# A change to a kernel

A Trainium2 kernel in raw Bass. Each change is traced through the code before it is run; then its result is given, and at the end why.

## The inputs

From the reference program:

~~~python
kernel_name = 'mk_conv_preact_d4_conv_nchw2048_r2_3e54d6'
~~~

The reference program's inputs, by name, type and shape:

~~~text
x: float32 [4, 1024, 32, 32]
L0_conv_cfc_w: float32 [1024, 3]
L0_conv_bn_w: float32 [1024]
L0_conv_bn_b: float32 [1024]
L1_conv_cfc_w: float32 [1024, 3]
L1_conv_bn_w: float32 [1024]
L1_conv_bn_b: float32 [1024]
L2_conv_cfc_w: float32 [1024, 3]
L2_conv_bn_w: float32 [1024]
L2_conv_bn_b: float32 [1024]
L3_conv_conv_w: float32 [1024, 1024, 1, 9]
L3_conv_conv_b: float32 [1024]
L3_conv_prelu_a: float32 []
~~~

## The kernel

This version passes the check below. Parts that the changes do not touch are left out, as marked.

~~~python
import concourse.bass as bass
from concourse import mybir
from contextlib import ExitStack
import itertools
def gated_norm_and_column_scan_kernel(nc, x_cols, w_t, gate_params, conv_bias, prelu_slope, out_cols):
    fp32 = mybir.dt.float32
    fp32r = mybir.dt.float32r
    bf16 = mybir.dt.bfloat16
    fp16 = mybir.dt.float16
    i32 = mybir.dt.int32
    ALU = mybir.AluOpType
    ACT = mybir.ActivationFunctionType
    AX = mybir.AxisListType
    P, CT, COLS, NH = x_cols.shape
    N = 4
    H = NH // N
    C = CT * P
    PIX = H * COLS
    LAYERS = gate_params.shape[1]
    GROUP = C // 32
    NSTAT = 3
    MEDIAN_RANK = C * NSTAT // 2 - 1
    GN_EPS = 1e-5
    FIRST_PULL, FIRST_SPAN = 0.703952253, 2.38924456
    THIRD = 0.375
    BN_DIV = 1.0 / (1.0 + 1e-5) ** 0.5
    HALF = C // 2
    STEPS = 2 * (COLS - 1)
    SEARCH_LO, SEARCH_WIDTH = -149 / 256, 2.0
    MARKS = 8
    SHARES = P // (N * MARKS)
    ROUNDS = 8
    STEP = [SEARCH_WIDTH / MARKS ** (k + 1) for k in range(ROUNDS)]
    MARKED = N * MARKS
    TERMS = MARKED + 2
    VALUES = NSTAT * CT
    EACH = VALUES // SHARES // 2 * P
    COUNT_LIMIT = 2 * MEDIAN_RANK + 0.5 - SHARES * EACH
    BIG = 1e30
    COPY_COL = COLS - 4
    WARM_UPS = 16
    ctx = ExitStack()
    with ctx:
        def sb(name, shape, dt=fp32):
            return ctx.enter_context(nc.sbuf_tensor(name, shape, dt))
        def pb(name, shape, dt=fp32):
            return ctx.enter_context(nc.psum_tensor(name, shape, dt))
        def sem(name):
            return ctx.enter_context(nc.semaphore(name))
        x_sb = sb("x_sb", [P, CT, COLS, NH])
        pairing = ExitStack()
        pairs = pairing.enter_context(nc.sbuf_tensor("pairs", [P, 4 * C + P], fp32))
# ... lines 53 to 55 left out
        w_raw = landing.enter_context(nc.sbuf_tensor("w_raw", [P, CT, C], fp32))
# ... lines 57 to 59 left out
        ident = sb("ident", [P, P])
        a_scale = sb("a_scale", [P, N, CT])
        a_shift = sb("a_shift", [P, N, CT])
        g_scale = sb("g_scale", [P, N, CT])
        g_shift = sb("g_shift", [P, N, CT])
# ... lines 65 to 69 left out
        def tmp(name, shape, dt=fp32):
            return scratch.enter_context(nc.sbuf_tensor(name, shape, dt))
# ... lines 72 to 76 left out
        cent = tmp("cent", [P, 1 + NSTAT, N, CT])
        grown = tmp("grown", [P, 2, N, CT])
        unit = tmp("unit", [P, N, NSTAT, CT])
        tall = tmp("tall", [P, N, NSTAT, CT])
        cube = tmp("cube", [P, N, NSTAT + 1, CT])
        below_flags = tmp("below_flags", [P, EACH], mybir.dt.uint8)
        params = tmp("params", [P, LAYERS, NSTAT + 2, CT])
        group_ones = tmp("group_ones", [P, P])
        ones_bf = tmp("ones_bf", [P, P], bf16)
        ones = tmp("ones", [P, P])
        eights = tmp("eights", [P, P // MARKS])
        places = tmp("places", [P, P // MARKS])
        own = tmp("own", [P, 2 * N])
        cells = tmp("cells", [P, 2 * MARKED])
        cell_once = tmp("cell_once", [P, TERMS], fp16)
        cell_twice = tmp("cell_twice", [P, TERMS], fp16)
        last_once = tmp("last_once", [P, 2, N, MARKS + 1], fp16)
        last_twice = tmp("last_twice", [P, 2, N, MARKS + 1], fp16)
        next_rank = tmp("next_rank", [P, 2, N, MARKS + 1], bf16)
        last_moves = tmp("last_moves", [P, 2, N, MARKS + 1])
        floors = tmp("floors", [P, 2, N])
        lo_by_image = tmp("lo_by_image", [P, N])
        below = tmp("below", [P, ROUNDS], fp16)
        balance = tmp("balance", [P, ROUNDS], fp16)
        spread = tmp("spread", [P, 2, N, VALUES])
        tops = tmp("tops", [P, 2 * N])
        middle = tmp("middle", [2 * N, 1])
        fold = tmp("fold", [2 * N, N])
        rstd = tmp("rstd", [P, 2, N, CT])
        var = tmp("var", [P, 2, N, CT])
        t1 = tmp("t1", [P, 2, N, CT])
        t2 = tmp("t2", [P, 2, N, CT])
        gate = tmp("gate", [P, N, CT])
        grow = tmp("grow", [P, N, CT])
        pull = tmp("pull", [P, N, CT])
        scaled = tmp("scaled", [P, N, CT])
        pulled = tmp("pulled", [P, N, CT])
        scratch.close()
        s_hi = sb("s_hi", [P, CT, NH], fp32r)
# ... lines 116 to 120 left out
        ps_values = spreading.enter_context(nc.psum_tensor("ps_values", [P, 2 * 512], fp32))
        spreading.close()
        ps_prods = pb("ps_prods", [P, 2 * HALF])
        ps_prod = [ps_prods[:, c * HALF:(c + 1) * HALF] for c in range(2)]
        ps_turns = pb("ps_turns", [P, 2 * 512])
        ps_turn = [ps_turns[:, r * 512:(r + 1) * 512] for r in range(2)]
        ps_below = pb("ps_below", [P, 2 * 512])
        ps_group = pb("ps_group", [P, 512])
        ps_pair = ps_group[:, 0:2 * N * CT]
        ps_means = ps_group[:, N * CT:2 * N * CT]
        ps_cells = [ps_group[:, 128 + 64 * r:128 + 64 * r + TERMS] for r in range(2)]
        ps_last = ps_group[:, 256:256 + 2 * N * (MARKS + 1)]
        ps_second = pb("ps_second", [P, 512])
        ps_var = ps_second[:, 0:N * CT]
        ps_mid = ps_second[:, 64:64 + P]
        ps_med = ps_second[:, 256:256 + N]
        ps_lows = ps_second[:, 384:384 + N]
        ps_warm = ps_below[:, 0:512]
        x_loaded = [[sem(f"x_loaded{ct}_{b}") for b in range(2)] for ct in range(CT)]
        act_summed = sem("act_summed")
# ... lines 141 to 152 left out
        dve_link = sem("dve_link")
        means_asked = sem("means_asked")
        means_given = sem("means_given")
        vars_asked = sem("vars_asked")
        vars_given = sem("vars_given")
        consts_ready = sem("consts_ready")
        unit_ready = sem("unit_ready")
        dve_copied = sem("dve_copied")
        act_copied = sem("act_copied")
        pool_copied = sem("pool_copied")
        x_back = sem("x_back")
        spread_low = sem("spread_low")
        spread_high = sem("spread_high")
        thr_ready = sem("thr_ready")
        lows_given = sem("lows_given")
        lo_ready = sem("lo_ready")
        act_counted = sem("act_counted")
        dve_counted = sem("dve_counted")
        cells_counted = sem("cells_counted")
        floors_ready = sem("floors_ready")
        tops_ready = sem("tops_ready")
        tops_turned = sem("tops_turned")
# ... lines 175 to 201 left out
        W_THIRDS = 3 * CT
        MASKS = 4
        CONSTS = 11 + 2 * (ROUNDS - 1)
        def w_third(tile, q):
            return tile[:, q // 3, q % 3 * C // 3:(q % 3 + 1) * C // 3]
        def over_rows(v, cts=CT):
            return v[:, :, :].rearrange("p n c -> p c n").unsqueeze(3).broadcast_to([P, cts, N, H])
        def column(w, ct0=0, cts=CT):
            return x_sb[:, ct0:ct0 + cts, bass.ds(w, 1), :].rearrange("p c w m -> p c (w m)")
        def by_image(col):
            return col.rearrange("p c (n h) -> p c n h", n=N)
        waste = [t[:, :].rearrange("p (w h) -> p w h", w=COLS) for t in (ps_prods, ps_turns)]
        def vector_images(ct):
            return N if ct == CT - 1 else 0
        SUMMED = range(1, CT - 1)
# ... lines 217 to 220 left out
        def copies(k):
            pair = x_sb[:, k, COPY_COL:COPY_COL + 2, :].rearrange("p w m -> p (w m)")
            each = unit[:, :, k, :].rearrange("p n c -> p c n").unsqueeze(3).broadcast_to([P, CT, N, MARKS])
            return pair.rearrange("p (c n j) -> p c n j", n=N, j=MARKS), each
        def copied(t):
            return x_sb[:, t // 2, COPY_COL + t % 2, :]
        moves = stage[:, HALF:HALF + ROUNDS * TERMS].rearrange("p (k t) -> p k t", k=ROUNDS)
# ... lines 228 to 233 left out
        def _(sp):
            for ct in range(CT):
                for b in range(2):
                    cols = slice(b * COLS // 2, (b + 1) * COLS // 2)
                    sp.dma_start(x_sb[:, ct, cols, :], x_cols[:, ct, cols, :]).then_inc(x_loaded[ct][b], 16)
            for ct in range(CT):
                sp.dma_start(w_raw[:, ct, :], w_t[:, ct, :]).then_inc(w_loaded[ct], 16)
            sp.wait_ge(spread_high, LAYERS)
            sp.dma_start(x_sb[:, :, COPY_COL:COLS, :], x_cols[:, :, COPY_COL:COLS, :]).then_inc(x_back, 16)
            sp.wait_ge(state_ready, 4)
            sp.dma_start(stage_col, x_cols[:, :, COLS - 1, :]).then_inc(x_again, 16)
            with sp.Fori(0, COLS - 2) as b:
                w = COLS - 1 - b
                sp.compute_val(w)
                sp.wait_ge(out_ready, b + 1)
                sp.dma_start(stage_col, x_cols[:, :, bass.ds(w - 1, 1), :].rearrange("p c w m -> p c (w m)"))\
                    .then_inc(x_again, 16)
                sp.dma_start(out_cols[bass.ds(w, 1)].rearrange("w p (c m) -> p c (w m)", c=CT), column(w))\
                    .then_inc(out_stored, 16)
            sp.wait_ge(out_ready, COLS - 1)
            sp.dma_start(out_cols[1].rearrange("p (c m) -> p c m", c=CT), column(1)).then_inc(out_stored, 16)
            for q in range(4):
                pair = slice(2 * q, 2 * q + 2)
                sp.wait_ge(column_added, (STEPS - 1) * 4 + q + 5)
                sp.dma_start(out_cols[0].rearrange("p (c m) -> p c m", c=CT)[:, pair, :], column(0, 2 * q, 2))\
                    .then_inc(out_stored, 16)
            sp.wait_ge(out_stored, (COLS + 3) * 16)
        @block.gpsimd
        def _(pool):
            pool.memset(ident[:, :], 0.0).then_inc(masks_started, 1)
            pool.memset(group_ones[:, :], 1.0 / GROUP).then_inc(masks_started, 1)
            pool.memset(ones_bf[:, :], 1.0).then_inc(masks_ready, 1)
            pool.memset(ones[:, :], 1.0).then_inc(masks_ready, 1)
            pool.wait_ge(masks_started, 2)
            pool.affine_select(out=ident[:, :], in_=ident[:, :], compare_op=ALU.not_equal, fill=1.0,
                               base=0, pattern=[[-1, P]], channel_multiplier=1).then_inc(masks_ready, 1)
            quads = P // GROUP
            by_group = group_ones[:, :].rearrange("p (q c) -> p q c", q=quads)
# ... lines 272 to 281 left out
            pool.affine_select(out=eights[:, :], in_=eights[:, :], compare_op=ALU.is_ge, fill=0.0,
                               base=0, pattern=[[-MARKS, P // MARKS]], channel_multiplier=1).then_inc(masks_started, 1)
            pool.iota(places[:, :], [[-MARKS, P // MARKS]], base=1, channel_multiplier=1,
                      allow_small_or_imprecise_dtypes=True).then_inc(masks_started, 1)
            pool.wait_ge(masks_started, 6)
            pool.affine_select(out=eights[:, :], in_=eights[:, :], compare_op=ALU.is_ge, fill=0.0,
# ... lines 288 to 303 left out
            for t in (cell_once, cell_twice):
                pool.memset(t[:, MARKED:TERMS], 0.0).then_inc(consts_ready, 1)
            for t in (last_once, last_twice, next_rank):
                pool.memset(t[:, :, :, :], 0.0).then_inc(masks_started, 1)
            pool.memset(last_moves[:, :, :, :], STEP[-1]).then_inc(consts_ready, 1)
            pool.wait_ge(masks_started, started + 5)
            by_mark = cells[:, 0:MARKED].rearrange("p (n j) -> p n j", n=N)
            for t, weight in ((cell_once, 1.0), (cell_twice, 2.0)):
                pool.tensor_scalar(t[:, 0:MARKED], cells[:, 0:MARKED], weight, 0.0, ALU.mult, ALU.add)\
                    .then_inc(consts_ready, 1)
            for t, weight in ((last_once, 1.0), (last_twice, 2.0)):
                for u in range(2):
                    pool.tensor_scalar(t[:, u, :, 0:MARKS], by_mark, weight, 0.0, ALU.mult, ALU.add)\
                        .then_inc(consts_ready, 1)
            pool.memset(next_rank[:, 1, :, 0:MARKS], -2.0 / P).then_inc(consts_ready, 1)
            pool.tensor_scalar(moves[:, 0, MARKED:MARKED + 1], places[:, 0:1], STEP[0], SEARCH_LO, ALU.mult, ALU.add)\
                .then_inc(consts_ready, 1)
            for k in range(ROUNDS - 1):
                pool.tensor_scalar(moves[:, k, 0:MARKED].rearrange("p (n j) -> p n j", n=N),
                                   own[:, 0:N].unsqueeze(2).broadcast_to([P, N, MARKS]), STEP[k], 0.0,
                                   ALU.mult, ALU.add).then_inc(consts_ready, 1)
                pool.tensor_scalar(moves[:, k, MARKED + 1:TERMS], places[:, 0:1], STEP[k + 1] - STEP[k], 0.0,
                                   ALU.mult, ALU.add).then_inc(consts_ready, 1)
            firsts = ident[:, 0:MARKED].rearrange("p (n j) -> p n j", n=N)[:, :, 0]
            pool.tensor_scalar(ident_mean, ident[:, :], 1.0 / PIX, 0.0, ALU.mult, ALU.add).then_inc(scale_ready, 1)
            for ct in SUMMED:
                for b in range(2):
                    pool.wait_ge(x_loaded[ct][b], 16)
                    if ct - SUMMED[0] >= 2:
                        pool.wait_ge(pairs_read, 2 * (ct - SUMMED[0] - 2) + b + 1)
# ... lines 334 to 338 left out
            pool.tensor_scalar(neg_slope[:, :], slope[:, :], -1.0, 0.0, ALU.mult, ALU.add).then_inc(folded, 1)
            for layer in range(LAYERS):
                pool.tensor_scalar(params[:, layer, NSTAT, :], params[:, layer, NSTAT, :], BN_DIV, 0.0,
                                   ALU.mult, ALU.add).then_inc(folded, 1)
                pool.wait_ge(folded, 2 * layer + 3)
                pool.tensor_tensor(params[:, layer, 0:NSTAT, :], params[:, layer, 0:NSTAT, :],
                                   params[:, layer, NSTAT, :].unsqueeze(1).broadcast_to([P, NSTAT, CT]),
                                   ALU.mult).then_inc(folded, 1)
            pool.wait_ge(consts_ready, CONSTS)
            w_thirds = iter(range(W_THIRDS))
            def split_low():
                for q in itertools.islice(w_thirds, 1):
                    pool.wait_ge(w_hi_done, q // 3 + 1)
                    pool.tensor_tensor(w_third(w_lo, q), w_third(w_raw, q), w_third(w_hi, q).bitcast(fp32), ALU.subtract)\
                        .then_inc(w_lo_done, 1)
            for layer in range(LAYERS):
                pool.wait_ge(unit_ready, 2 * layer + 2)
                pool.tensor_copy(*copies(2)).then_inc(pool_copied, 1)
                pool.wait_ge(spread_high, layer + 1)
                split_low()
                for k in range(1, ROUNDS):
                    pool.wait_ge(thr_ready, layer * (ROUNDS - 1) + k)
                    if k == ROUNDS - 1:
                        pool.tensor_scalar(lo_by_image[:, :], firsts, moves[:, k, MARKED:MARKED + 1], 0.0,
                                           ALU.mult, ALU.add).then_inc(lo_ready, 1)
                    split_low()
        @block.scalar
        def _(act):
            act.dma_start(params[:, :, :, :], gate_params).then_inc(params_loaded, 16)
            act.dma_start(bias[:, :], conv_bias).then_inc(params_loaded, 16)
            act.dma_start(slope[:, :], prelu_slope.partition_broadcast(P)).then_inc(params_loaded, 16)
            act.wait_ge(masks_ready, 2)
            act.activation(ps_prods[0:2 * N, 0:1], ones[0:2 * N, 0:1], ACT.Sigmoid).then_inc(act_summed, 1)
            passes = 1
            def plane_sum(plane, func, out, **affine):
                nonlocal passes
                if passes >= 2:
                    act.wait_ge(act_summed, passes - 1)
                act.activation(waste[passes % 2][:, 0:plane.shape[1], :], plane, func,
                               accum_out=out, **affine).then_inc(act_summed, 1)
                passes += 1
            def plane_of(n, ct):
                return x_sb[:, ct, :, n * H:(n + 1) * H]
            for ct in range(CT - 1):
                for b in range(2):
# ... lines 384 to 398 left out
            def split_high(count):
                for ct in itertools.islice(w_tiles, count):
                    act.wait_ge(w_loaded[ct], 16)
                    act.activation(w_hi[:, ct, :], w_raw[:, ct, :], ACT.Copy).then_inc(w_hi_done, 1)
            def count_signs(layer, k):
                with nc.allow_low_precision(reason="whole numbers up to 384 are exact in float16"):
                    act.activation(act_signs, ps_halves[0], ACT.Sign, bias=moves[:, k, MARKED:MARKED + 1], scale=-1.0,
                                   accum_out=balance[:, k:k + 1]).then_inc(act_counted, 1)
            split_high(3)
            act.wait_ge(consts_ready, CONSTS)
            for layer in range(LAYERS):
                act.wait_ge(unit_ready, 2 * layer + 1)
                act.activation(*copies(1), ACT.Copy).then_inc(act_copied, 1)
                act.wait_ge(spread_low, layer + 1)
                if layer > 0:
                    act.wait_ge(act_counted, layer * ROUNDS)
                count_signs(layer, 0)
                for k in range(1, ROUNDS):
                    act.wait_ge(thr_ready, layer * (ROUNDS - 1) + k)
                    act.wait_ge(act_counted, layer * ROUNDS + k)
                    count_signs(layer, k)
                act.wait_ge(logits_ready, layer + 1)
# ... lines 421 to 424 left out
            def copy_raw(i, c, r, bank=None):
                half = slice(r * 256, r * 256 + 256)
                act.wait_ge(column_added, i * 4 + (2 * c + r + 3))
                act.activation(act_buf[:, half], ps_prod[c if bank is None else bank][:, half], ACT.Copy)                    .then_inc(raw_copied, 1)
            def biased_sides(i, c, r):
                act.wait_ge(transposed, i * 4 + (2 * c + r + 1))
# ... lines 431 to 460 left out
        def _(pe):
            pe.wait_ge(masks_ready, MASKS)
            pe.wait_ge(consts_ready, CONSTS)
            def keep_warm(count, bank):
                for _ in range(count):
                    pe.matmul(bank[:, :], ones_bf[:, :], ones_bf[:, :].unsqueeze(1).broadcast_to([P, 4, P]), start=True, stop=True)
# ... lines 467 to 479 left out
            keep_warm(11, ps_warm)
            flat = "p n c -> p (n c)"
            for layer in range(LAYERS + 1):
                pe.wait_ge(means_asked, layer + 1)
                if layer == 0:
                    pe.matmul(ps_means, group_ones[:, :], cent[:, 1, :, :].rearrange(flat), start=True, stop=True)\
                        .then_inc(means_given, 1)
                    keep_warm(2, ps_warm)
                    pe.wait_ge(vars_asked, 1)
                    pe.matmul(ps_var, group_ones[:, :], cent[:, 0, :, :].rearrange(flat), start=True, stop=True)\
                        .then_inc(vars_given, 1)
                else:
                    pe.matmul(ps_pair, group_ones[:, :], grown[:, :, :, :].rearrange("p a n c -> p (a n c)"),
                              start=True, stop=True).then_inc(means_given, 1)
                if layer == LAYERS:
                    break
                if layer > 0:
                    keep_warm(6, ps_warm)
                keep_warm(8, ps_warm)
                for t in range(2 * NSTAT):
# ... lines 500 to 503 left out
                    elif t == 4:
                        pe.wait_ge(pool_copied, layer + 1)
                    last = pe.transpose(ps_halves[t // NSTAT][:, t % NSTAT * P:(t % NSTAT + 1) * P], copied(t), ident[:, :])
                    if t == NSTAT - 1:
                        last.then_inc(spread_low, 1)
                last.then_inc(spread_high, 1)
                def over_lanes(counts, k):
                    return counts[:, k:k + 1].broadcast_to([P, P])
                for k in range(ROUNDS - 1):
                    keep_warm(2, ps_warm)
                    pe.wait_ge(act_counted, layer * ROUNDS + k + 1)
                    pe.matmul(ps_cells[k % 2], over_lanes(balance, k), cell_once[:, :], start=True, stop=False)
                    pe.wait_ge(dve_counted, layer * ROUNDS + k + 1)
                    pe.matmul(ps_cells[k % 2], over_lanes(below, k), cell_twice[:, :], start=False, stop=True)\
                        .then_inc(cells_counted, 1)
                k = ROUNDS - 1
                pe.wait_ge(lo_ready, layer + 1)
                pe.matmul(ps_lows, ones[:, :], lo_by_image[:, :], start=True, stop=True).then_inc(lows_given, 1)
                both = "p u n j -> p (u n j)"
                pe.matmul(ps_last, ones_bf[:, :], next_rank[:, :, :, :].rearrange(both), start=True, stop=False)
                pe.wait_ge(act_counted, layer * ROUNDS + k + 1)
                pe.matmul(ps_last, over_lanes(balance, k), last_once[:, :, :, :].rearrange(both), start=False, stop=False)
                pe.wait_ge(dve_counted, layer * ROUNDS + k + 1)
                pe.matmul(ps_last, over_lanes(below, k), last_twice[:, :, :, :].rearrange(both), start=False, stop=True)\
                    .then_inc(floors_ready, 1)
                keep_warm(2, ps_warm)
                pe.wait_ge(tops_ready, layer + 1)
                pe.matmul(ps_mid[0:2 * N, 0:P], tops[:, :], ident[:, :], start=True, stop=True)\
                    .then_inc(tops_turned, 1)
                keep_warm(1, ps_warm)
                pe.wait_ge(median_ready, layer + 1)
                pe.matmul(ps_med, middle[:, 0:1].broadcast_to([2 * N, P]), fold[:, :], start=True, stop=True)\
                    .then_inc(median_spread, 1)
                keep_warm(5, ps_warm)
            pe.wait_ge(w_lo_done, W_THIRDS)
            for _ in range(WARM_UPS):
                pe.matmul(ps_warm, w_hi[:, 0, 0:P], w_hi[:, 0, 0:HALF], start=True, stop=True)
            def unit_products(c, k, between=None, part=None, low=None):
                cols = slice(0, HALF) if part is None else slice(part * 256, part * 256 + 256)
                out = ps_prod[0 if part else c][:, cols]
                w_cols = slice(c * HALF + cols.start, c * HALF + cols.stop)
                pe.matmul(out, s_hi[:, k, :], w_hi[:, k, w_cols], start=(k == 0), stop=False)
                if between:
                    between()
                pe.matmul(out, s_hi[:, k, :], w_lo[:, k, w_cols], start=False, stop=False)
                if low:
                    low()
                return pe.matmul(out, s_lo[:, k, :], w_hi[:, k, w_cols],
                                 start=False, stop=(k == CT - 1))
            def turn(r, copies):
                pe.wait_ge(raw_copied, copies)
                for j in range(2):
                    q = 2 * r + j
                    last = pe.transpose(ps_turn[r][:, j * P:(j + 1) * P], act_buf[:, q * P:(q + 1) * P], ident[:, :])
                last.then_inc(transposed, 1)
# ... lines 559 to 641 left out
        def _(dve):
            links = [0]
            def mark(ins):
                links[0] += 1
                ins.then_inc(dve_link, 1)
                return links[0]
            def after(count):
                dve.wait_ge(dve_link, count)
            def link(ins):
                after(mark(ins))
            def rsqrt_seed(out, a):
                return dve.tensor_scalar(out.bitcast(i32), a.bitcast(i32), -0.5, float(0x5F1FFFF9), ALU.mult, ALU.add)
            def rsqrt_steps(out, a, u, v):
                link(dve.scalar_tensor_tensor(v, u, -THIRD * FIRST_PULL, a, ALU.mult, ALU.mult))
                link(dve.scalar_tensor_tensor(out, v, THIRD * FIRST_PULL * FIRST_SPAN, out, ALU.add, ALU.mult))
                link(dve.tensor_tensor(u, out, out, ALU.mult))
                link(dve.scalar_tensor_tensor(v, u, -1.0 / THIRD ** 2, a, ALU.mult, ALU.mult))
                link(dve.scalar_tensor_tensor(u, v, 10.0 / 3.0, v, ALU.add, ALU.mult))
                link(dve.scalar_tensor_tensor(out, u, 5.0, out, ALU.add, ALU.mult))
            group_var, plane_var = var[:, 0, :, :], var[:, 1, :, :]
            group_rstd, plane_rstd = rstd[:, 0, :, :], rstd[:, 1, :, :]
            def plane_tops(ct, cols, out):
                return dve.tensor_reduce(out, x_sb[:, ct, cols, :].rearrange("p w (n h) -> p n w h", n=N), AX.XY, ALU.max)
            def plane_means(ct):
                first = vector_images(ct)
                dve.wait_ge(pairs_read, 2 * (ct - SUMMED[0]) + 2)
                dve.tensor_reduce(mean_var[:, first:N, ct, 0],
                                  ps_sums[ct % 2].rearrange("p (w n h) -> p n w h", w=4, n=N)[:, first:N, :, :],
                                  AX.XY, ALU.add).then_inc(means_summed, 1)
            for ct in range(CT):
# ... lines 672 to 688 left out
            dve.wait_ge(act_summed, act_passes)
            dve.tensor_copy(cent[:, 1, :, :], mean_var[:, :, :, 0]).then_inc(means_asked, 1)
            halves = mark(dve.tensor_tensor(cent[:, 2, :, :], half_max[:, 0, :, :], half_max[:, 1, :, :], ALU.max))
            dve.tensor_scalar(plane_var, mean_var[:, :, :, 1], PIX / (PIX - 1.0), 1e-30, ALU.mult, ALU.max)
# ... lines 693 to 696 left out
            def layer_constants():
                dve.memset(a_scale[:, :, :], 1.0)
                dve.memset(a_shift[:, :, :], 0.0)
                dve.wait_ge(masks_ready, MASKS)
                dve.wait_ge(consts_ready, CONSTS)
                dve.wait_ge(params_loaded, 48)
                dve.wait_ge(folded, 2 * LAYERS + 2)
                added = mark(dve.tensor_tensor(fold[:, :], ident[0:2 * N, 0:N], ident[0:2 * N, N:2 * N], ALU.add))
                dve.tensor_copy(cube[:, :, NSTAT, :],
                                params[:, 0, NSTAT + 1, :].unsqueeze(1).broadcast_to([P, N, CT]))
                after(added)
                dve.tensor_scalar(fold[:, :], fold[:, :], -0.5, None, ALU.mult)
            def first_norm():
                dve.wait_ge(means_given, 1)
                means = ps_means.rearrange("p (n c) -> p n c", n=N)
                link(dve.tensor_tensor(cent[:, 1:3, :, :], cent[:, 1:3, :, :],
                                       means.unsqueeze(1).broadcast_to([P, 2, N, CT]), ALU.subtract))
                link(dve.tensor_tensor(t2[:, 0, :, :], cent[:, 1, :, :], cent[:, 1, :, :], ALU.mult))
                dve.scalar_tensor_tensor(cent[:, 0, :, :], plane_var, (PIX - 1.0) / PIX, t2[:, 0, :, :],
                                         ALU.mult, ALU.add).then_inc(vars_asked, 1)
                dve.tensor_scalar(pull[:, :, :], means, -1.0, None, ALU.mult)
                layer_constants()
                dve.wait_ge(vars_given, 1)
                link(dve.tensor_scalar(group_var.rearrange("p n c -> p (n c)"), ps_var, GN_EPS, None, ALU.add))
                both = "p a n c -> p (a n c)"
                out, a, u, v = (t[:, :, :, :].rearrange(both) for t in (rstd, var, t1, t2))
                link(rsqrt_seed(out, a))
                link(dve.tensor_tensor(u, out, out, ALU.mult))
                rsqrt_steps(out, a, u, v)
                link(dve.tensor_tensor(cent[:, 3, :, :], plane_var, plane_rstd, ALU.mult))
            def next_norm(layer):
                by_two = grow[:, :, :].unsqueeze(1).broadcast_to([P, 2, N, CT])
                link(dve.tensor_tensor(grow[:, :, :], gate[:, :, :], group_rstd, ALU.mult))
                link(dve.scalar_tensor_tensor(grown[:, :, :, :], by_two, 1.0, cent[:, 0:2, :, :], ALU.add, ALU.mult))
                dve.scalar_tensor_tensor(grown[:, 0, :, :], grow[:, :, :], 1.0, grown[:, 0, :, :], ALU.add, ALU.mult)\
                    .then_inc(means_asked, 1)
                dve.tensor_tensor(pulled[:, :, :], pull[:, :, :], grow[:, :, :], ALU.mult)
                link(dve.tensor_tensor(scaled[:, :, :], a_scale[:, :, :], grow[:, :, :], ALU.mult))
                dve.tensor_tensor(pull[:, :, :], pull[:, :, :], pulled[:, :, :], ALU.add)
                link(dve.scalar_tensor_tensor(cent[:, 2:4, :, :], by_two, 1.0, cent[:, 2:4, :, :], ALU.add, ALU.mult))
                dve.wait_ge(means_given, layer + 1)
                squares, means = (ps_pair.rearrange("p (a n c) -> p a n c", a=2, n=N)[:, a, :, :] for a in range(2))
                one, two = t1[:, 0, :, :], t2[:, 0, :, :]
                done = mark(dve.tensor_scalar(two, means, 1.0, None, ALU.mult))
                dve.tensor_tensor(pull[:, :, :], pull[:, :, :], means, ALU.subtract)
                after(done)
                done = mark(dve.scalar_tensor_tensor(one, two, -1.0, two, ALU.mult, ALU.mult))
                if layer < LAYERS:
                    dve.tensor_tensor(cent[:, 1, :, :], grown[:, 1, :, :], means, ALU.subtract)
                after(done)
                done = mark(dve.scalar_tensor_tensor(group_var, one, GN_EPS, squares, ALU.add, ALU.add))
                if layer < LAYERS:
                    dve.tensor_tensor(cent[:, 2, :, :], cent[:, 2, :, :], means, ALU.subtract)
                after(done)
                done = mark(rsqrt_seed(group_rstd, group_var))
                dve.tensor_tensor(a_scale[:, :, :], a_scale[:, :, :], scaled[:, :, :], ALU.add)
                after(done)
                done = mark(dve.tensor_tensor(one, group_rstd, group_rstd, ALU.mult))
                dve.tensor_tensor(a_shift[:, :, :], a_shift[:, :, :], pulled[:, :, :], ALU.add)
                after(done)
                rsqrt_steps(group_rstd, group_var, one, two)
            def median(layer):
                values = unit[:, :, :, :].rearrange("p n k c -> p n (k c)")
                dve.wait_ge(spread_high, layer + 1)
                for k in range(ROUNDS):
                    if k > 0:
                        dve.wait_ge(thr_ready, layer * (ROUNDS - 1) + k)
                    with nc.allow_low_precision(reason="whole numbers up to 384 are exact in float16"):
                        dve.tensor_scalar(below_flags[:, :], ps_halves[1], moves[:, k, MARKED:MARKED + 1], 0.0,
                                          ALU.is_lt, ALU.add, accum_out=below[:, k:k + 1]).then_inc(dve_counted, 1)
                    if k < ROUNDS - 1:
                        if layer > 0 and k == 0:
                            dve.tensor_tensor(t1[:, 0, :, :], cent[:, 1, :, :], cent[:, 1, :, :], ALU.mult)
                        if layer > 0 and k == 1:
                            dve.scalar_tensor_tensor(t2[:, 0, :, :], cent[:, 3, :, :], (PIX - 1.0) / PIX,
                                                     cent[:, 3, :, :], ALU.mult, ALU.mult)
                        if layer > 0 and k == 2:
                            dve.tensor_tensor(cent[:, 0, :, :], t1[:, 0, :, :], t2[:, 0, :, :], ALU.add)
                        dve.wait_ge(cells_counted, layer * (ROUNDS - 1) + k + 1)
                        dve.scalar_tensor_tensor(moved, ps_cells[k % 2], COUNT_LIMIT, moves[:, k, :],
                                                 ALU.is_le, ALU.mult,
                                                 accum_out=moves[:, k + 1, MARKED:MARKED + 1]).then_inc(thr_ready, 1)
                dve.wait_ge(lows_given, layer + 1)
                link(dve.tensor_scalar(last_moves[:, :, :, MARKS], ps_lows.unsqueeze(1).broadcast_to([P, 2, N]),
                                       -STEP[-1], None, ALU.add))
                dve.wait_ge(floors_ready, layer + 1)
                link(dve.scalar_tensor_tensor(last_moved, ps_last.rearrange("p (u n j) -> p u n j", u=2, n=N),
                                              COUNT_LIMIT, last_moves[:, :, :, :], ALU.is_le, ALU.mult))
                link(dve.tensor_reduce(floors[:, :, :], last_moved, AX.X, ALU.add))
                each = values.unsqueeze(1).broadcast_to([P, 2, N, VALUES])
                link(dve.tensor_tensor(spread[:, :, :, :], each,
                                       floors[:, :, :].unsqueeze(3).broadcast_to([P, 2, N, VALUES]), ALU.is_lt))
                link(dve.scalar_tensor_tensor(spread[:, :, :, :], spread[:, :, :, :], -BIG, each,
                                              ALU.mult, ALU.subtract))
                dve.tensor_reduce(tops[:, :].rearrange("p (u n) -> p u n", u=2),
                                  spread[:, :, :, :], AX.X, ALU.max)\
                    .then_inc(tops_ready, 1)
                dve.wait_ge(tops_turned, layer + 1)
                dve.tensor_reduce(middle[:, :], ps_mid[0:2 * N, 0:P], AX.X, ALU.max).then_inc(median_ready, 1)
                dve.wait_ge(median_spread, layer + 1)
            for layer in range(LAYERS):
                if layer == 0:
                    first_norm()
                else:
                    dve.tensor_copy(cube[:, :, NSTAT, :],
                                    params[:, layer, NSTAT + 1, :].unsqueeze(1).broadcast_to([P, N, CT]))
                    next_norm(layer)
                dve.tensor_tensor(unit[:, :, 0:2, :].rearrange("p n k c -> p k n c"), cent[:, 1:3, :, :],
                                  group_rstd.unsqueeze(1).broadcast_to([P, 2, N, CT]), ALU.mult).then_inc(unit_ready, 1)
                dve.tensor_tensor(unit[:, :, 2, :], cent[:, 3, :, :], group_rstd, ALU.mult).then_inc(unit_ready, 1)
                dve.wait_ge(unit_ready, 2 * layer + 1)
                dve.tensor_copy(*copies(0)).then_inc(dve_copied, 1)
                median(layer)
                flat = "p n k c -> p n (k c)"
                link(dve.tensor_tensor(tall[:, :, :, :].rearrange(flat), unit[:, :, :, :].rearrange(flat),
                                       ps_med.unsqueeze(2).broadcast_to([P, N, VALUES]), ALU.subtract))
                dve.tensor_tensor(cube[:, :, 0:NSTAT, :], tall[:, :, :, :], tall[:, :, :, :], ALU.mult)
                weights = params[:, layer, 0:NSTAT, :].unsqueeze(1).broadcast_to([P, N, NSTAT, CT])
                link(dve.tensor_tensor(tall[:, :, :, :], tall[:, :, :, :], weights, ALU.mult))
                link(dve.tensor_tensor(cube[:, :, 0:NSTAT, :], cube[:, :, 0:NSTAT, :], tall[:, :, :, :], ALU.mult))
                dve.tensor_reduce(gate[:, :, :], cube[:, :, :, :].rearrange("p n k c -> p n c k"), AX.X, ALU.add)\
                    .then_inc(logits_ready, 1)
                dve.wait_ge(gates_ready, layer + 1)
            next_norm(LAYERS)
            dve.tensor_tensor(g_scale[:, :, :], a_scale[:, :, :], group_rstd, ALU.mult)
            link(dve.tensor_tensor(g_shift[:, :, :], pull[:, :, :], group_rstd, ALU.mult))
            def norm_column(w, count):
                dve.tensor_tensor(by_image(column(w)), by_image(column(w)), over_rows(g_scale), ALU.mult)\
                    .then_inc(norm_scaled, 1)
                dve.wait_ge(norm_scaled, count + 1)
                dve.tensor_tensor(by_image(column(w)), by_image(column(w)), over_rows(g_shift), ALU.add)\
                    .then_inc(norm_ready, 1)
            def state_high(pair, ct0, nth):
                dve.wait_ge(column_added, nth)
                dve.tensor_scalar(s_hi[:, ct0:ct0 + 2, :], pair, 1.0, None, ALU.mult)\
                    .then_inc(hi_written, 1)
            def state_low(pair, ct0, nth):
                dve.wait_ge(hi_written, nth - 4)
                dve.tensor_tensor(s_lo[:, ct0:ct0 + 2, :], pair,
                                  s_hi[:, ct0:ct0 + 2, :].bitcast(fp32), ALU.subtract).then_inc(state_ready, 1)
            def scan_step(i, w, last=False):
                for c in range(2):
                    def add_above(r):
                        y = act_buf[:, r * 256:(r + 1) * 256].rearrange("p (c m) -> p c m", c=2)
                        col = column(w, 4 * c + 2 * r, 2)
                        dve.wait_ge(biased, i * 4 + (2 * c + r + 1))
                        dve.scalar_tensor_tensor(col, y, 0.0, col, ALU.max, ALU.add).then_inc(above_added, 1)
                    def add_below(r):
                        below = ps_below[:, r * 512:r * 512 + 256].rearrange("p (c m) -> p c m", c=2)
                        col = column(w, 4 * c + 2 * r, 2)
                        dve.wait_ge(above_added, i * 4 + (2 * c + r + 1))
                        dve.wait_ge(negated, i * 4 + (2 * c + r + 1))
                        dve.scalar_tensor_tensor(col, below, neg_slope[:, 0:1], col, ALU.mult, ALU.add)\
                            .then_inc(column_added, 1)
# ... lines 851 to 863 left out
            def gated_column(nth):
                dve.wait_ge(x_again, nth * 16)
                dve.tensor_tensor(by_image(stage_col), by_image(stage_col), over_rows(a_scale), ALU.mult)\
                    .then_inc(out_scaled, 1)
                dve.wait_ge(out_scaled, nth)
                dve.tensor_tensor(by_image(stage_col), by_image(stage_col), over_rows(a_shift), ALU.add)\
                    .then_inc(out_shifted, 1)
            def output_column(w, nth, pairs):
                dve.wait_ge(state_ready, pairs)
                dve.wait_ge(out_shifted, nth)
                dve.tensor_tensor(column(w), column(w), stage_col, ALU.add).then_inc(out_ready, 1)
# ... lines 875 to 922 left out
def kernel(x, L0_conv_cfc_w, L0_conv_bn_w, L0_conv_bn_b, L1_conv_cfc_w, L1_conv_bn_w, L1_conv_bn_b,
# ... lines 924 to 942 left out
    args = [nc.dram_tensor(name, a.shape, mybir.dt.from_np(a.dtype), kind="ExternalInput").ap()
            for name, a in arrays.items()]
    out = nc.dram_tensor("out_cols", (w, p, ct * n * h), mybir.dt.float32, kind="ExternalOutput").ap()
# ... lines 946 to 949 left out
~~~

## The check

Each version is built for the chip and then run in the instruction-level simulator with its race detector on. The run must end, and the outputs must be finite and agree with the reference within bounds. A version can fail by a data race, a semaphore race, a deadlock, NaN or inf, wrong values, a read of memory that it has not written, or a refusal by the build. The simulator fills memory that was never written with NaN and refuses most reads of bytes that still belong to an earlier tile. The race detector takes semaphore waits and drains, with what follows from them, as order. Queue order serves between TensorE's matmuls and transposes, except in the row-tile case below; on another engine it does not order a compute instruction's write after an earlier compute instruction's read, whatever the distance. It also counts as data races, when nothing orders them, two engines on one PSUM bank and 32-partition quadrant, reads included; two matmuls from different row tiles of one tiling mode into one bank and quadrant; and two Pool instructions in which different Q7 cores both read or both write the same 16 partitions, the cores being counted from each operand's start partition. A wait on an engine's compute instruction covers its earlier compute instructions. Most reads of SBUF or PSUM bytes last written under another tensor's name are refused, padding included.

## Change 1, to the kernel above

~~~diff
--- before.py
+++ after.py
@@ -22,7 +22,10 @@
     MEDIAN_RANK = C * NSTAT // 2 - 1
     GN_EPS = 1e-5
     FIRST_PULL, FIRST_SPAN = 0.703952253, 2.38924456
-    THIRD = 0.375
+    ROOT_SCALE = -(0.375 * FIRST_PULL ** 5) ** (1.0 / 7.0)
+    ROOT_SPAN = -ROOT_SCALE * FIRST_SPAN
+    ROOT_UNIT = ROOT_SCALE ** 3 / FIRST_PULL ** 2
+    ROOT_LINEAR, ROOT_CONST = -10.0 / 3.0 * ROOT_UNIT, 5.0 * ROOT_UNIT ** 2
     BN_DIV = 1.0 / (1.0 + 1e-5) ** 0.5
     HALF = C // 2
     STEPS = 2 * (COLS - 1)
@@ -95,7 +98,6 @@
         next_rank = tmp("next_rank", [P, 2, N, MARKS + 1], bf16)
         last_moves = tmp("last_moves", [P, 2, N, MARKS + 1])
         floors = tmp("floors", [P, 2, N])
-        lo_by_image = tmp("lo_by_image", [P, N])
         below = tmp("below", [P, ROUNDS], fp16)
         balance = tmp("balance", [P, ROUNDS], fp16)
         spread = tmp("spread", [P, 2, N, VALUES])
@@ -126,10 +128,9 @@
         ps_turn = [ps_turns[:, r * 512:(r + 1) * 512] for r in range(2)]
         ps_below = pb("ps_below", [P, 2 * 512])
         ps_group = pb("ps_group", [P, 512])
-        ps_pair = ps_group[:, 0:2 * N * CT]
         ps_means = ps_group[:, N * CT:2 * N * CT]
         ps_cells = [ps_group[:, 128 + 64 * r:128 + 64 * r + TERMS] for r in range(2)]
-        ps_last = ps_group[:, 256:256 + 2 * N * (MARKS + 1)]
+        ps_last = ps_below[:, 512:512 + 2 * N * (MARKS + 1)]
         ps_second = pb("ps_second", [P, 512])
         ps_var = ps_second[:, 0:N * CT]
         ps_mid = ps_second[:, 64:64 + P]
@@ -165,7 +166,6 @@
         spread_high = sem("spread_high")
         thr_ready = sem("thr_ready")
         lows_given = sem("lows_given")
-        lo_ready = sem("lo_ready")
         act_counted = sem("act_counted")
         dve_counted = sem("dve_counted")
         cells_counted = sem("cells_counted")
@@ -324,7 +324,6 @@
                                    ALU.mult, ALU.add).then_inc(consts_ready, 1)
                 pool.tensor_scalar(moves[:, k, MARKED + 1:TERMS], places[:, 0:1], STEP[k + 1] - STEP[k], 0.0,
                                    ALU.mult, ALU.add).then_inc(consts_ready, 1)
-            firsts = ident[:, 0:MARKED].rearrange("p (n j) -> p n j", n=N)[:, :, 0]
             pool.tensor_scalar(ident_mean, ident[:, :], 1.0 / PIX, 0.0, ALU.mult, ALU.add).then_inc(scale_ready, 1)
             for ct in SUMMED:
                 for b in range(2):
@@ -358,9 +357,6 @@
                 split_low()
                 for k in range(1, ROUNDS):
                     pool.wait_ge(thr_ready, layer * (ROUNDS - 1) + k)
-                    if k == ROUNDS - 1:
-                        pool.tensor_scalar(lo_by_image[:, :], firsts, moves[:, k, MARKED:MARKED + 1], 0.0,
-                                           ALU.mult, ALU.add).then_inc(lo_ready, 1)
                     split_low()
         @block.scalar
         def _(act):
@@ -489,8 +485,11 @@
                     pe.matmul(ps_var, group_ones[:, :], cent[:, 0, :, :].rearrange(flat), start=True, stop=True)\
                         .then_inc(vars_given, 1)
                 else:
-                    pe.matmul(ps_pair, group_ones[:, :], grown[:, :, :, :].rearrange("p a n c -> p (a n c)"),
-                              start=True, stop=True).then_inc(means_given, 1)
+                    pe.matmul(ps_means, group_ones[:, :], grown[:, 1, :, :].rearrange(flat), start=True, stop=True)\
+                        .then_inc(means_given, 1)
+                    pe.wait_ge(vars_asked, layer + 1)
+                    pe.matmul(ps_var, group_ones[:, :], grown[:, 0, :, :].rearrange(flat), start=True, stop=True)\
+                        .then_inc(vars_given, 1)
                 if layer == LAYERS:
                     break
                 if layer > 0:
@@ -517,10 +516,12 @@
                     pe.matmul(ps_cells[k % 2], over_lanes(below, k), cell_twice[:, :], start=False, stop=True)\
                         .then_inc(cells_counted, 1)
                 k = ROUNDS - 1
-                pe.wait_ge(lo_ready, layer + 1)
-                pe.matmul(ps_lows, ones[:, :], lo_by_image[:, :], start=True, stop=True).then_inc(lows_given, 1)
                 both = "p u n j -> p (u n j)"
                 pe.matmul(ps_last, ones_bf[:, :], next_rank[:, :, :, :].rearrange(both), start=True, stop=False)
+                firsts = ident[:, 0:MARKED].rearrange("p (n j) -> p n j", n=N)[:, :, 0]
+                pe.wait_ge(thr_ready, layer * (ROUNDS - 1) + k)
+                pe.matmul(ps_lows, moves[:, k, MARKED:MARKED + 1].broadcast_to([P, P]), firsts, start=True, stop=True)\
+                    .then_inc(lows_given, 1)
                 pe.wait_ge(act_counted, layer * ROUNDS + k + 1)
                 pe.matmul(ps_last, over_lanes(balance, k), last_once[:, :, :, :].rearrange(both), start=False, stop=False)
                 pe.wait_ge(dve_counted, layer * ROUNDS + k + 1)
@@ -651,13 +652,18 @@
                 after(mark(ins))
             def rsqrt_seed(out, a):
                 return dve.tensor_scalar(out.bitcast(i32), a.bitcast(i32), -0.5, float(0x5F1FFFF9), ALU.mult, ALU.add)
-            def rsqrt_steps(out, a, u, v):
-                link(dve.scalar_tensor_tensor(v, u, -THIRD * FIRST_PULL, a, ALU.mult, ALU.mult))
-                link(dve.scalar_tensor_tensor(out, v, THIRD * FIRST_PULL * FIRST_SPAN, out, ALU.add, ALU.mult))
-                link(dve.tensor_tensor(u, out, out, ALU.mult))
-                link(dve.scalar_tensor_tensor(v, u, -1.0 / THIRD ** 2, a, ALU.mult, ALU.mult))
-                link(dve.scalar_tensor_tensor(u, v, 10.0 / 3.0, v, ALU.add, ALU.mult))
-                link(dve.scalar_tensor_tensor(out, u, 5.0, out, ALU.add, ALU.mult))
+            unit_marks = [0]
+            def root_first(a, u, v):
+                link(dve.scalar_tensor_tensor(v, u, ROOT_SCALE, a, ALU.mult, ALU.mult))
+                return mark(dve.scalar_tensor_tensor(u, v, ROOT_SPAN, v, ALU.add, ALU.mult))
+            def root_base(out, v):
+                return mark(dve.scalar_tensor_tensor(out, v, ROOT_SPAN, out, ALU.add, ALU.mult))
+            def root_second(u, v):
+                return mark(dve.scalar_tensor_tensor(u, v, ROOT_SPAN, u, ALU.add, ALU.mult))
+            def root_sum(u, v):
+                return mark(dve.scalar_tensor_tensor(v, u, ROOT_LINEAR, u, ALU.add, ALU.mult))
+            def rooted(out, v, base):
+                return dve.scalar_tensor_tensor(out, v, ROOT_CONST, base, ALU.add, ALU.mult)
             group_var, plane_var = var[:, 0, :, :], var[:, 1, :, :]
             group_rstd, plane_rstd = rstd[:, 0, :, :], rstd[:, 1, :, :]
             def plane_tops(ct, cols, out):
@@ -722,20 +728,37 @@
                 out, a, u, v = (t[:, :, :, :].rearrange(both) for t in (rstd, var, t1, t2))
                 link(rsqrt_seed(out, a))
                 link(dve.tensor_tensor(u, out, out, ALU.mult))
-                rsqrt_steps(out, a, u, v)
-                link(dve.tensor_tensor(cent[:, 3, :, :], plane_var, plane_rstd, ALU.mult))
+                first = root_first(a, u, v)
+                based = root_base(out, v)
+                after(first)
+                second = root_second(u, v)
+                after(based)
+                dve.tensor_tensor(tall[:, :, 0:2, :].rearrange("p n k c -> p k n c"), cent[:, 1:3, :, :],
+                                  group_rstd.unsqueeze(1).broadcast_to([P, 2, N, CT]), ALU.mult)
+                after(second)
+                summed = root_sum(u, v)
+                based = mark(dve.tensor_tensor(cent[:, 3, :, :], plane_var, plane_rstd, ALU.mult))
+                after(summed)
+                unit_marks[0] = mark(rooted(unit[:, :, 0, :], t2[:, 0, :, :], tall[:, :, 0, :]))
+                rooted(unit[:, :, 1, :], t2[:, 0, :, :], tall[:, :, 1, :]).then_inc(unit_ready, 1)
+                after(based)
+                rooted(cent[:, 3, :, :], t2[:, 1, :, :], cent[:, 3, :, :])
+                link(rooted(group_rstd, t2[:, 0, :, :], group_rstd))
+                dve.tensor_tensor(unit[:, :, 2, :], cent[:, 3, :, :], group_rstd, ALU.mult).then_inc(unit_ready, 1)
             def next_norm(layer):
                 by_two = grow[:, :, :].unsqueeze(1).broadcast_to([P, 2, N, CT])
                 link(dve.tensor_tensor(grow[:, :, :], gate[:, :, :], group_rstd, ALU.mult))
-                link(dve.scalar_tensor_tensor(grown[:, :, :, :], by_two, 1.0, cent[:, 0:2, :, :], ALU.add, ALU.mult))
+                dve.scalar_tensor_tensor(grown[:, 1, :, :], grow[:, :, :], 1.0, cent[:, 1, :, :], ALU.add, ALU.mult)\
+                    .then_inc(means_asked, 1)
+                link(dve.scalar_tensor_tensor(grown[:, 0, :, :], grow[:, :, :], 1.0, cent[:, 0, :, :], ALU.add, ALU.mult))
                 dve.scalar_tensor_tensor(grown[:, 0, :, :], grow[:, :, :], 1.0, grown[:, 0, :, :], ALU.add, ALU.mult)\
-                    .then_inc(means_asked, 1)
+                    .then_inc(vars_asked, 1)
                 dve.tensor_tensor(pulled[:, :, :], pull[:, :, :], grow[:, :, :], ALU.mult)
                 link(dve.tensor_tensor(scaled[:, :, :], a_scale[:, :, :], grow[:, :, :], ALU.mult))
                 dve.tensor_tensor(pull[:, :, :], pull[:, :, :], pulled[:, :, :], ALU.add)
                 link(dve.scalar_tensor_tensor(cent[:, 2:4, :, :], by_two, 1.0, cent[:, 2:4, :, :], ALU.add, ALU.mult))
                 dve.wait_ge(means_given, layer + 1)
-                squares, means = (ps_pair.rearrange("p (a n c) -> p a n c", a=2, n=N)[:, a, :, :] for a in range(2))
+                squares, means = (t.rearrange("p (n c) -> p n c", n=N) for t in (ps_var, ps_means))
                 one, two = t1[:, 0, :, :], t2[:, 0, :, :]
                 done = mark(dve.tensor_scalar(two, means, 1.0, None, ALU.mult))
                 dve.tensor_tensor(pull[:, :, :], pull[:, :, :], means, ALU.subtract)
@@ -744,6 +767,7 @@
                 if layer < LAYERS:
                     dve.tensor_tensor(cent[:, 1, :, :], grown[:, 1, :, :], means, ALU.subtract)
                 after(done)
+                dve.wait_ge(vars_given, layer + 1)
                 done = mark(dve.scalar_tensor_tensor(group_var, one, GN_EPS, squares, ALU.add, ALU.add))
                 if layer < LAYERS:
                     dve.tensor_tensor(cent[:, 2, :, :], cent[:, 2, :, :], means, ALU.subtract)
@@ -754,7 +778,30 @@
                 done = mark(dve.tensor_tensor(one, group_rstd, group_rstd, ALU.mult))
                 dve.tensor_tensor(a_shift[:, :, :], a_shift[:, :, :], pulled[:, :, :], ALU.add)
                 after(done)
-                rsqrt_steps(group_rstd, group_var, one, two)
+                first = root_first(group_var, one, two)
+                based = root_base(group_rstd, two)
+                after(first)
+                second = root_second(one, two)
+                after(based)
+                if layer < LAYERS:
+                    dve.tensor_tensor(tall[:, :, 0:2, :].rearrange("p n k c -> p k n c"), cent[:, 1:3, :, :],
+                                      group_rstd.unsqueeze(1).broadcast_to([P, 2, N, CT]), ALU.mult)
+                else:
+                    dve.tensor_tensor(scaled[:, :, :], a_scale[:, :, :], group_rstd, ALU.mult)
+                after(second)
+                summed = root_sum(one, two)
+                if layer < LAYERS:
+                    dve.tensor_tensor(tall[:, :, 2, :], cent[:, 3, :, :], group_rstd, ALU.mult)
+                else:
+                    dve.tensor_tensor(pulled[:, :, :], pull[:, :, :], group_rstd, ALU.mult)
+                after(summed)
+                if layer < LAYERS:
+                    unit_marks[0] = mark(rooted(unit[:, :, 0, :], two, tall[:, :, 0, :]))
+                    rooted(unit[:, :, 1, :], two, tall[:, :, 1, :]).then_inc(unit_ready, 1)
+                    rooted(unit[:, :, 2, :], two, tall[:, :, 2, :]).then_inc(unit_ready, 1)
+                else:
+                    rooted(g_scale[:, :, :], two, scaled[:, :, :])
+                    link(rooted(g_shift[:, :, :], two, pulled[:, :, :]))
             def median(layer):
                 values = unit[:, :, :, :].rearrange("p n k c -> p n (k c)")
                 dve.wait_ge(spread_high, layer + 1)
@@ -801,11 +848,10 @@
                     dve.tensor_copy(cube[:, :, NSTAT, :],
                                     params[:, layer, NSTAT + 1, :].unsqueeze(1).broadcast_to([P, N, CT]))
                     next_norm(layer)
-                dve.tensor_tensor(unit[:, :, 0:2, :].rearrange("p n k c -> p k n c"), cent[:, 1:3, :, :],
-                                  group_rstd.unsqueeze(1).broadcast_to([P, 2, N, CT]), ALU.mult).then_inc(unit_ready, 1)
-                dve.tensor_tensor(unit[:, :, 2, :], cent[:, 3, :, :], group_rstd, ALU.mult).then_inc(unit_ready, 1)
-                dve.wait_ge(unit_ready, 2 * layer + 1)
+                after(unit_marks[0])
                 dve.tensor_copy(*copies(0)).then_inc(dve_copied, 1)
+                if layer > 0:
+                    link(rooted(group_rstd, t2[:, 0, :, :], group_rstd))
                 median(layer)
                 flat = "p n k c -> p n (k c)"
                 link(dve.tensor_tensor(tall[:, :, :, :].rearrange(flat), unit[:, :, :, :].rearrange(flat),
@@ -818,8 +864,6 @@
                     .then_inc(logits_ready, 1)
                 dve.wait_ge(gates_ready, layer + 1)
             next_norm(LAYERS)
-            dve.tensor_tensor(g_scale[:, :, :], a_scale[:, :, :], group_rstd, ALU.mult)
-            link(dve.tensor_tensor(g_shift[:, :, :], pull[:, :, :], group_rstd, ALU.mult))
             def norm_column(w, count):
                 dve.tensor_tensor(by_image(column(w)), by_image(column(w)), over_rows(g_scale), ALU.mult)\
                     .then_inc(norm_scaled, 1)
~~~

### Trace

1. Hunks in order:
 - Constants: `THIRD` goes; `ROOT_SCALE`, `ROOT_SPAN`, `ROOT_UNIT`, `ROOT_LINEAR`, `ROOT_CONST` come.
 - SBUF: `lo_by_image` goes.
 - PSUM: `ps_pair` goes; `ps_last` moves from `ps_group` to `ps_below[:, 512:584]`.
 - Semaphore `lo_ready` goes, with Pool's `firsts` and its `lo_by_image` multiply.
 - PE: the paired means matmul becomes `ps_means` (grown 1) and `ps_var` (grown 0, after `vars_asked`). `ps_lows` takes `moves` as stationary operand and `firsts` as moving operand, after the first `ps_last` matmul.
 - DVE: new root helpers; `first_norm` and `next_norm` write `unit` themselves through `tall`; `next_norm(LAYERS)` writes `g_scale` and `g_shift`; the loop waits `after(unit_marks[0])` and finishes `group_rstd` later.

2. Arithmetic. Let s = `ROOT_SCALE`, F = 0.7039, S = 2.389, q = a·y². `root_first` gives v = s·q and u = s²·q(q−S). `root_base` gives |s|(S−q)y, which is |s|r/F for the old first estimate r. `root_second` gives s³q(q−S)² = `ROOT_UNIT`·z with z = a·r². `root_sum` gives `ROOT_UNIT`²(z²−10z/3), and `rooted` multiplies base by `ROOT_UNIT`²(z²−10z/3+5). The factor is |s|⁷/F⁵ = 0.375, as before. Python binds the power before the minus, so no complex number arises. Values agree.

3. `ps_last`: does its new place collide? The first `ps_last` matmul now issues without waiting for round 6's move, while DVE may still read `ps_cells[0]` in `ps_group`; the new place is another bank, so that pair is separate. `ps_warm` is `ps_below[:, 0:512]`, also another bank, and 72 fp32 columns fit from column 512. By the Trainium skill's PSUM page, `first_mm` clears bits only in the bank it writes, so neither warm-ups nor the `ps_lows` start in `ps_second` disturb the open group. Its previous reader, DVE's `last_moved`, precedes `tops_ready`, for which PE waited in the prior layer. Where `act_signs`, `moved` and `last_moved` lie is left out.

4. `ps_lows`: before, sum over p of 1·(moves[p]·ident[p,8n]); now moves[p]·ident[p,8n] directly. Both give moves[8n]. The fp32 operands are in SBUF, with four moving columns at a step of eight. `pe.wait_ge(thr_ready, layer * (ROUNDS - 1) + k)` with k=7 is 7 in layer 0 and 14 in layer 1, met by the instruction that writes `moves[:, 7, 32]` as its accumulator output. The rewrite in the next layer follows DVE's `lows_given` wait. This closes.

5. `ps_var` in later layers: DVE adds one `vars_asked` in `first_norm` and one per `next_norm`; PE waits layer+1, including LAYERS, and DVE waits `vars_given` at layer+1 before `squares`. No cycle: the request is issued before the means wait. `ps_second` was last read as `ps_med`, earlier in DVE's queue and covered by later links before `vars_asked`. The next PE write there, `ps_lows`, follows `thr_ready`. While DVE reads `ps_means`, PE writes `ps_var` in another bank. This closes.

6. `grown`: row 1 is written with `means_asked` and PE reads only row 1 there. Row 0 is linked before its in-place multiply, whose increment is `vars_asked`. `cent[:, 1]` is overwritten only after `means_given`. No fault here.

7. `first_norm`, with marks counted from n: `first`=n+1 (after the linked v), `based`=n+2, `second`=n+3, `summed`=n+4, the `cent[:, 3]` product n+5, `unit[0]` n+6. `tall` rows 0 and 1 are issued before `summed`, so `after(summed)` covers them. `after(based)` at n+5 covers `cent[:, 3]`. The linked `group_rstd` covers `cent[:, 3]` before `unit[2]`. ACT's wait at 1 is met by `unit[1]` and Pool's at 2 by `unit[2]`. Layer 0 is ordered.

8. `next_norm`, layer 1: the order is `after(second)`; `summed = mark(...root_sum...)`; `tall[:, :, 2, :] = cent[:, 3] * group_rstd` with no mark; `after(summed)`; `unit[0]` marked; `unit[1]`; `unit[2]` reading `tall[:, :, 2, :]`. Which wait covers that write? `summed` was issued before it, so its count, say m, can be reached while the `tall` row 2 write is unfinished. A wait on a compute instruction covers it and the engine's earlier compute instructions, not a later one. `unit[0]`'s mark is m+1, first awaited by `after(unit_marks[0])`, after `unit[2]` has been issued. Nothing orders this write before the read.

9. Could distance close it? Two Vector instructions stand between. The Trainium skill's VectorE page says a same-engine read after a write is not made safe by the DRAIN, and notes that one intervening op removed the staleness in its measurement. That bears on hardware; the check takes waits and drains as order. The printed code also waits at such distances: `after(based)` with `second` between, and `after(unit_marks[0])` with two or more instructions between. Whether the detector accepts distance for a read after a write is not settled by the check's wording, which names only writes after reads.

10. Same pattern at LAYERS: `pulled = pull * group_rstd` after `summed`, then `after(summed)`, `g_scale`, then `g_shift` reading `pulled`. Only one instruction stands between, and again no wait covers the write. `scaled` is before `summed`, hence covered.

11. Remaining: the late `rooted(group_rstd, ...)` in layers above 0 follows `after(unit_marks[0])`, which covers the `tall` reads of `group_rstd`; `t2[:, 0]` is still intact, as round 1 of `median` rewrites it only after the link. `copies(0)` reads only `unit[0]`. Median's reads of all `unit` rows follow `spread_high`, which follows the copies. `tall` is rewritten only after links from the previous layer's readers. These close.

12. Weighing: values, semaphore counts and PSUM banks hold. Two Vector reads, `tall[:, :, 2, :]` in layers above 0 and `pulled` at the end, take bytes written by an instruction issued after the only awaited mark. The missing order exists on every schedule, and the `tall` row is met first. The forecast is a data race; the doubt is whether queue distance is accepted.

Verdict before the run: it fails with a data race (chance of passing: 36 in 100).

### Result

The version failed with a data race.

~~~text
RaceCondition: Single-core race (core 0)
READ(tall) without proper synchronization with prior op WRITE(tall) which is DVE instruction #117, but this READ is only synchronized with DVE instructions through #116.
Prior Instruction I-1612 : DVE TensorTensor out=[dt.float32@tall_set+16:[[96, 128], [24, 4], [1, 8]]] in=[dt.float32@cent_set+96:[[128, 128], [1, 32]], dt.float32@rstd_set:[[64, 128], [1, 32]]] op=AluOpType.mult 
Current Instruction I-1616 : DVE TensorScalarPtr out=[dt.float32@unit_set+16:[[96, 128], [24, 4], [1, 8]]] in=[dt.float32@t2_set:[[64, 128], [1, 32]], 1.9511688920982095, dt.float32@tall_set+16:[[96, 128], [24, 4], [1, 8]]] op0=AluOpType.add reverse0=False op1=AluOpType.mult reverse1=False apply_transpose=False is_tensor_scalar_addr=False is_scalar_tensor_tensor=True is_tensor_tensor_scan=False negate_second_output=False  update:S[unit_ready]++1
~~~

## Trying a fix

Step 8 found this: write #117 (I-1612) fills `tall` row 2 at offset 16, after `root_sum`, #116, the last instruction the read I-1616 is ordered behind. Step 10's `pulled` has the same slip. Issuing `root_sum` after both products lets `after(summed)` cover them without another wait.

~~~diff
--- before.py
+++ after.py
@@ -790,9 +790,9 @@
                     dve.tensor_tensor(scaled[:, :, :], a_scale[:, :, :], group_rstd, ALU.mult)
                 after(second)
-                summed = root_sum(one, two)
                 if layer < LAYERS:
                     dve.tensor_tensor(tall[:, :, 2, :], cent[:, 3, :, :], group_rstd, ALU.mult)
                 else:
                     dve.tensor_tensor(pulled[:, :, :], pull[:, :, :], group_rstd, ALU.mult)
+                summed = root_sum(one, two)
                 after(summed)
                 if layer < LAYERS:
~~~

The mark awaited by `after(summed)` now follows the `tall` row 2 and `pulled` products, so the reads in `unit[2]` and `g_shift` are covered. Their inputs are ready after `after(based)`, `root_sum` touches neither, and all counts stay the same. The later layers and the scan may still hide a fault, since the run stopped in a later layer's norm; the printed orders there close on recount. Chance of passing: 88 in 100.

The patched version passed the check.

The pass confirms the order for `tall` row 2. `pulled` was mended in the same patch, so its need for the mend was never tested alone, and the patched version was not run on a chip. The patch cures the fault: `after(summed)` now covers both products. In `next_norm` no product stands any longer between `root_sum` and the wait on it, and `unit` rows 0 and 1 and `g_scale` there now also wait for a product that they do not read.

## Why change 1 failed

A wait on a compute instruction covers that instruction and the engine's earlier compute instructions, not later ones; the check's wording and the message give that rule. Before the change, `rsqrt_steps` ended in a `link`, so `group_rstd` was finished before the `unit` and `g_shift` products read it, and no intermediate row of `tall` or `pulled` lay between. Harm on a chip is unclear: the Trainium skill's VectorE page holds that the DRAIN does not make such a read safe, but in its measurement one intervening op removed the staleness, and here two ops stand before the `tall` read and one before the `pulled` read.

The trace in hindsight. The forecast of a data race was right, and step 8 decided it. Step 9's open doubt is settled: two Vector instructions of distance do not count as order for a read after a write. Step 10's `pulled` was not reached by the failing run; the patched version supplies that missing order too, by issuing `root_sum` after either product. Step 3 left the places of `act_signs`, `moved` and `last_moved` open, and the verdict did not rest on them.

To carry over. When independent Vector work is slipped between a marked instruction and the wait on its mark, check that each result of that work is covered, before its first reader, by a wait on that work or on a later compute instruction of the engine, or by a drain; the earlier mark does not cover it.
